# A change to a kernel

A Trainium2 kernel in raw Bass. Each change is traced through the code before it is run; then its result is given, and at the end why.

## The inputs

The reference program's inputs, by name, type and shape:

~~~text
x: float32 [32, 128, 512]
ctx_512: float32 [32, 128, 128]
g_xattn: float32 [1]
g_ffn: float32 [1]
L0_ffn_Wg1: float32 [8, 512]
L0_ffn_Wg2: float32 [8, 8]
L0_ffn_Wup: float32 [8, 256, 512]
L0_ffn_bup: float32 [8, 256]
L0_ffn_Wdown: float32 [8, 512, 256]
L0_ffn_bdown: float32 [8, 512]
~~~

## The kernel

This version passes the check below. Parts that the changes do not touch are left out, as marked.

~~~python
import concourse.bass as bass
from concourse import mybir
from contextlib import ExitStack
F32 = mybir.dt.float32
F32R = mybir.dt.float32r
BF16 = mybir.dt.bfloat16
I32 = mybir.dt.int32
U32 = mybir.dt.uint32
ALU = mybir.AluOpType
ACT = mybir.ActivationFunctionType
X_AXIS = mybir.AxisListType.X
P = 128
B, S, D = 32, 128, 512
KV, G, HD = 8, 4, 16
H = KV * G
E, HE = 8, 256
DC, HC = D // P, HE // P
# ... lines 18 to 42 stand in the diff
def wait(eng, sem, value):
    if not isinstance(value, int) or value > 0:
        eng.wait_ge(sem, value)
def pipeline(eng, step, steps, first, last, unroll):
    for s in range(first):
        step(s, s % unroll)
    with eng.Fori(0, (last - first) // unroll) as i:
        for u in range(unroll):
            step(i * unroll + (first + u), (first + u) % unroll)
# ... lines 52 to 68 stand in the diff
        def sb(name, shape, dt, stack=top):
            return stack.enter_context(nc.sbuf_tensor(name, shape, dt))
        def sem(name):
# ... lines 72 to 83 stand in the diff
        p12 = ExitStack()
# ... lines 85 to 105 stand in the diff
        c_in = [sb(f"c_in{i}", [P, P], F32, p1) for i in range(2)]
        q_perm = sb("q_perm", [P, D], F32, p1)
        q_t = [sb(f"q_t{i}", [P, D], F32, p1) for i in range(RING)]
# ... lines 109 to 111 left out
        slot_i = [sb(f"slot_i{i}", [P, 2], I32, p1) for i in range(RING)]
# ... lines 113 to 115 left out
        z_t = sb("z_t", [P, D], F32, p1)
# ... lines 117 to 123 left out
        before = sb("before", [P, P], BF16, p1)
# ... lines 125 to 146 left out
        pos = sb("pos", [P, E], F32, p1)
# ... lines 148 to 154 left out
        y1 = [sb(f"y1_{i}", [P, D], F32, p23) for i in range(YRING)]
        y2 = [sb(f"y2_{i}", [P, D], F32, p23) for i in range(YRING)]
        coef = [sb(f"coef{i}", [P, B], F32, p23) for i in range(2)]
        rows_all = sb("rows_all", [P, 2 * B], I32, p23)
# ... lines 159 to 165 left out
        y_sb = [sb(f"y_sb{i}", [P, D], F32, p2) for i in range(2)]
        egap = sb("egap", [P, B], F32, p2)
        p2.close()
# ... lines 169 to 177 stand in the diff
        bank_q, bank_a, bank_b, bank_c = (top.enter_context(nc.psum_tensor(f"bank_{n}", [P, 512], F32)) for n in "qabc")
        bank = [s_ps[:, 0:512], s_ps[:, 512:1024], st_ps[:, 0:512], st_ps[:, 512:1024],
                bank_q[:, :], bank_a[:, :], bank_b[:, :], bank_c[:, :]]
        const_ready = sem("const_ready")
# ... lines 182 to 203 left out
        rank_done, pos_done, run_done, slot_done, sloti_done, slotall_done = (
            sem(n) for n in ("rank_done", "pos_done", "run_done", "slot_done", "sloti_done", "slotall_done"))
# ... lines 206 to 213 stand in the diff
            sem(n) for n in ("ft_done", "zh_done", "zl_done", "up_done", "u_done", "tanh_done", "h_done"))
        ht_done, hh_done, hl_done, dn_done, y_done = (sem(n) for n in ("ht_done", "hh_done", "hl_done", "dn_done", "y_done"))
        y_stored = [sem(f"y_stored{i}") for i in range(2)]
        held = [sem(f"held{i}") for i in range(1)]
        y1_loaded = [sem(f"y1_loaded{i}") for i in range(YRING)]
        y2_loaded = [sem(f"y2_loaded{i}") for i in range(YRING)]
# ... lines 220 to 228 stand in the diff
        block = top.enter_context(nc.Block())
        def ring2(b, p, per=16):
            return (b - p) * (per // 2) + per
# ... lines 232 to 234 left out
        def _(sp):
            def step(s, u):
# ... lines 237 to 244 left out
                if valid(b):
                    wait(sp, z_done, b - 1)
                    wait(sp, res_stored[p], ring2(b - 2, p))
                    sp.dma_start(x_res[p][:, :], x_d[bass.ds(b, 1), :, :].rearrange("a s d -> (a s) d")).then_inc(res_loaded[p], 16)
                b = s - O_LOAD
# ... lines 250 to 272 stand in the diff
            sp.wait_ge(v_done, B)
            sp.wait_ge(qt_done, B)
            sp.wait_ge(st_done[1], 2 * B)
            sp.wait_ge(pv_done, 2 * B)
            sp.dma_start(bup[:, :], bup_d.to_broadcast([P, E * HE])).then_inc(bup_loaded, 16)
            sp.dma_start(bdn[:, :], bdn_d.to_broadcast([P, E * D])).then_inc(bdn_loaded, 16)
            for p in range(2):
# ... lines 280 to 285 stand in the diff
                             ).then_inc(r_loaded[m % RRING], 16)
# ... lines 287 to 303 stand in the diff
                sp.dma_start(out_d[m:m + 1, :, :].rearrange("a s d -> (a s) d"), r_in[m % RRING][:, :]
# ... lines 305 to 324 stand in the diff
            def hold(i, n):
                wait(pool, held[i], n)
                g.tensor_tensor(tock[:, i:i + 1], tick[:, :], tick[:, :], ALU.mult).then_inc(held[i], 1)
            g.memset(ident_f[:, :], 0.0).then_inc(const_ready, 1)
            g.memset(ident_b[:, :], 0.0).then_inc(const_ready, 1)
            g.memset(before[:, :], 0.0).then_inc(const_ready, 1)
            g.memset(ones_b[:, :], 1.0).then_inc(const_ready, 1)
# ... lines 332 to 352 stand in the diff
            g.affine_select(out=before[:, :], in_=before[:, :], compare_op=ALU.is_ge, fill=1.0, base=0,
                            pattern=[[-1, P]], channel_multiplier=1).then_inc(const_ready, 1)
# ... lines 355 to 359 left out
            last = g.memset(v_aug[0][:, :].rearrange("p (k c) -> p k c", c=32)[:, :, HD:HD + 1], 1.0)
            for i in range(1, RING):
                last = g.memset(v_aug[i][:, :].rearrange("p (k c) -> p k c", c=32)[:, :, HD:HD + 1], 1.0)
            last.then_inc(const_ready, 1)
            def step(s, u):
# ... lines 365 to 381 left out
                if valid(b7):
                    pool.wait_ge(sloti_done, b7 + 1)
# ... lines 384 to 390 stand in the diff
                    wait(pool, n_done, b0)
# ... lines 392 to 414 stand in the diff
                    pool.wait_ge(r_loaded[n % RRING], 16 * (n // RRING + 1))
# ... lines 416 to 431 stand in the diff
            a = nc.scalar
            act.dma_start(gates_raw[:, 0:1], gx_d.rearrange("(a n) -> a n", a=1).to_broadcast([P, 1])).then_inc(const_dma, 16)
            act.dma_start(gates_raw[:, 1:2], gf_d.rearrange("(a n) -> a n", a=1).to_broadcast([P, 1])).then_inc(const_dma, 16)
# ... lines 435 to 441 stand in the diff
                b1, p1_, r1 = s - O_NORM, (u - O_NORM) % 2, (u - O_NORM) % RING
                b3, p3_ = s - O_ST, (u - O_ST) % 2
                b4 = s - O_OUT
                b5 = s - O_GATE
# ... lines 446 to 487 left out
                    o_out(b4, 1)
# ... lines 489 to 508 stand in the diff
                t, p = s - 3, (u - 3) % 2
                if valid(t, TILES):
# ... lines 511 to 514 left out
                if valid(t, TILES):
                    act.wait_ge(ft_done, t + 1)
# ... lines 517 to 528 stand in the diff
                    act.wait_ge(u_done, t + 1)
# ... lines 530 to 537 left out
            tile_pipeline(act, tile_step)
# ... lines 539 to 545 stand in the diff
            v.tensor_scalar(parity[:, 0:1], parity[:, 1:2], -1.0, 1.0, ALU.mult, ALU.add).then_inc(parity_done, 1)
# ... lines 547 to 564 left out
            def step_of(ins):
                link[0] += 1
                ins.then_inc(tab_step, 1)
# ... lines 568 to 629 stand in the diff
                if n == 0:
                    dve.wait_ge(exp2_done, 1)
                    then(v.tensor_scalar(coef[0][:, :], egap[:, :], 1.0, None, ALU.add))
                if n == 1:
                    then(v.reciprocal(coef[0][:, :], coef[0][:, :]))
                if n == 2:
                    dve.wait_ge(gate_ready, 1)
                    then(v.tensor_scalar(coef[0][:, :], coef[0][:, :], gates[:, 1:2], None, ALU.mult))
                if n == 3:
                    v.tensor_tensor(coef[1][:, :], coef[0][:, :], egap[:, :], ALU.mult).then_inc(coef_step, 1)
            def step(s, u):
# ... lines 641 to 683 left out
                if valid(b5):
                    dve.wait_ge(o_stats, b5 + 1)
# ... lines 686 to 694 stand in the diff
                    dve.wait_ge(lg2_done, b6 + 1)
# ... lines 696 to 739 left out
                if valid(b6):
                    dve.wait_ge(idxf_done, b6 + 1)
                    v.tensor_scalar(m1[p6_][:, :], e_diff[:, 0:E], idxf[:, 0:1], None,
# ... lines 743 to 760 stand in the diff
                t, p = s - 3, (u - 3) % 2
                if valid(t, TILES):
# ... lines 763 to 789 left out
                if valid(t, TILES):
                    dve.wait_ge(tanh_done, t + 1)
# ... lines 792 to 811 stand in the diff
                                       ALU.mult, ALU.add).then_inc(late1, 1)
                dve.wait_ge(late1, i + 1)
                dve.wait_ge(y2_late_in[i], 16)
                v.scalar_tensor_tensor(r_late[i][:, :], y2_late[i][:, :], coef[1][:, m:m + 1], r_late[i][:, :],
                                       ALU.mult, ALU.add).then_inc(late2, 1)
# ... lines 817 to 823 stand in the diff
                b1, p1_ = s - O_NORM, (u - O_NORM) % 2
                b2, r2 = s - O_S, (u - O_S) % RING
                b3, p3_, r3 = s - O_ST, (u - O_ST) % 2, (u - O_ST) % RING
                b4, p4_, r4 = s - O_OUT, (u - O_OUT) % 2, (u - O_OUT) % RING
                b5, q5 = s - O_GATE, (u - O_GATE) % RING
                b6 = s - O_ROUTE
                b7, p7_ = s - O_SLOT, (u - O_SLOT) % 2
                ends = isinstance(s, int)
# ... lines 832 to 921 left out
                if valid(b1):
# ... lines 923 to 933 left out
                    for g_ in range(G):
                        last = t_.transpose(bank_q[:, P * g_:P * g_ + P], q_perm[:, P * g_:P * g_ + P], ident_f[:, :])
                    last.then_inc(qt_done, 1)
                scores(3)
                if valid(b5):
# ... lines 939 to 943 left out
                    for c in range(DC):
                        last = t_.transpose(bank_c[:, P * c:P * c + P], z[q5][:, P * c:P * c + P], ident_f[:, :])
                    last.then_inc(zt_done, 1)
# ... lines 947 to 960 stand in the diff
                t, p, r = s - 1, (u - 1) % 2, (u - 1) % RING
                if valid(t, TILES):
                    pe.wait_ge(tile_loaded[r], ring4(t, r, 16))
                    for c in range(DC):
                        last = t_.transpose(bank[p][:, P * c:P * c + P], z_s[r][:, P * c:P * c + P], ident_f[:, :])
                    last.then_inc(ft_done, 1)
                t, p = s - 3, (u - 3) % 2
                if valid(t, TILES):
                    pe.wait_ge(h_done, t + 1)
                    for c in range(HC):
                        last = t_.transpose(bank[4 + p][:, P * c:P * c + P], t_sb[p][:, P * c:P * c + P], ident_f[:, :])
# ... lines 972 to 1023 left out
~~~

## The check

Each version is built for the chip and then run in the instruction-level simulator with its race detector on. The run must end, and the outputs must be finite and agree with the reference within bounds. A version can fail by a data race, a semaphore race, a deadlock, NaN or inf, wrong values, a read of memory that it has not written, or a refusal by the build. The simulator fills memory that was never written with NaN and refuses most reads of bytes that still belong to an earlier tile.

## Change 1, to the kernel above

~~~diff
--- before.py
+++ after.py
@@ -18,25 +18,35 @@
 PAIRS = KV // 2
 ROWS32 = 2 * HD
 HALF = G * P
-NA = 21
-NB = B - NA
-SPLIT = ((0, NA), (NA, NB))
-REGION = tuple(P + n * S for _, n in SPLIT)
-NTILES = tuple(2 * n + E - 1 for _, n in SPLIT)
-TILE0 = (0, NTILES[0])
-TILES = sum(NTILES)
-ROWS = tuple(E * n for n in REGION)
+SEG = (11, 18, 25, 32)
+GAP = SEG[1] - SEG[0]
+STAGES = len(SEG) + 1
+KNOWN = STAGES - 1
+GROUPS = STAGES * E
+NM = SEG[-2]
+NL = B - NM
+REGION = B * S + P
+ROWS = E * REGION
+TILES = 2 * B + E - 1
+EARLY = 2 * SEG[0] - (E - 1)
+FROM = (0, EARLY, 2 * SEG[0], 2 * SEG[1], 2 * SEG[2])
+CHUNK = 7
+CHUNKS = -(-B // CHUNK)
+CAPMAX = SEG[2]
 WCHUNK = 512
 WCOLS = E * (DC * HE + HC * D)
 DOWN0 = E * DC * HE
 EPS = 1e-5
-TAB0 = 30
+TAB0 = 32
+LOOP1 = 28
 O_LOAD, O_NORM, O_S, O_ST, O_OUT, O_GATE, O_ROUTE, O_SLOT = range(8)
 STEPS = B + O_SLOT
 LOOP0 = 12
 YRING = 3
 RRING = 4
-MIX0 = NTILES[0] + 9
+MIX = ([37 + 13 * i // 10 for i in range(SEG[0])] + [52 + 2 * i for i in range(GAP)]
+       + [66 + 3 * i // 2 for i in range(GAP)])
+TSTEPS = TILES + 5
 RING = 4
 def valid(b, n=B):
     return not isinstance(b, int) or 0 <= b < n
@@ -52,17 +62,15 @@
     for s in range(last, steps):
         step(s, s % unroll)
 def tile_pipeline(eng, step):
-    for s in range(TILES + 4):
+    for s in range(TSTEPS):
         step(s, s % 16, s == 0)
-def split_at(b):
-    return isinstance(b, int) and b >= NA
-def part_of(t):
-    return 1 if isinstance(t, int) and t >= NTILES[0] else 0
 def mixed_at(s):
-    return [m for m in range(NA) if isinstance(s, int) and MIX0 + m * (TILES + 2 - MIX0) // (NA - 1) == s]
+    return [m for m in range(NM) if MIX[m] == s]
+def tiles_through(n):
+    return 2 * n + E - 1
 def block_kernel(nc, x_d, ctx_d, gx_d, gf_d, wg1_d, wg2_d, w_d, bup_d, bdn_d, out_d):
-    slots_d = [nc.dram_tensor(f"slots{i}", (ROWS[i], D), F32, kind="Internal").ap() for i in range(2)]
-    y_d = [nc.dram_tensor(f"expert_out{i}", (NTILES[i] * P, D), F32, kind="Internal").ap() for i in range(2)]
+    slots_d = nc.dram_tensor("slots", (ROWS, D), F32, kind="Internal").ap()
+    y_d = nc.dram_tensor("expert_out", (TILES * P, D), F32, kind="Internal").ap()
     x2_d = nc.dram_tensor("x2_scratch", (B, S, D), F32, kind="Internal").ap()
     top = ExitStack()
     with top:
@@ -72,12 +80,12 @@
             return top.enter_context(nc.semaphore(name))
         slot_all = sb("slot_all", [P, 2 * B], F32)
         gap_all = sb("gap_all", [P, B], F32)
-        run = [sb(f"run{i}", [P, E], F32) for i in range(2)]
-        ebase = [sb(f"ebase{i}", [P, E], F32) for i in range(2)]
+        filled = sb("filled", [P, (B + 1) * E], F32)
+        ends = sb("ends", [P, E], I32)
         tick = sb("tick", [P, 1], F32)
         tock = sb("tock", [P, 3], F32)
         ident_f = sb("ident_f", [P, P], F32)
-        iota_t = sb("iota_t", [P, NTILES[0]], F32)
+        iota_t = sb("iota_t", [P, TILES], F32)
         e_diff = sb("e_diff", [P, E * E], F32)
         gates = sb("gates", [P, 2], F32)
         gates_raw = sb("gates_raw", [P, 2], F32)
@@ -85,21 +93,19 @@
         w_hi = sb("w_hi", [P, WCOLS], F32R, p12)
         w_lo = sb("w_lo", [P, WCOLS], F32R, p12)
         z_s = [sb(f"z_s{i}", [P, D], F32, p12) for i in range(RING)]
-        count = sb("count", [P, E], F32, p12)
-        ntile = sb("ntile", [P, E], F32, p12)
-        tend = sb("tend", [P, E], F32, p12)
-        row0 = sb("row0", [P, E], F32, p12)
-        past = sb("past", [P, NTILES[0] * E], F32, p12)
-        pastw = sb("pastw", [P, NTILES[0] * E], F32, p12)
-        tile_e = sb("tile_e", [P, NTILES[0]], F32, p12)
-        tile_r = sb("tile_r", [P, NTILES[0]], F32, p12)
+        count = sb("count", [P, GROUPS], F32, p12)
+        cap = sb("cap", [P, GROUPS], F32, p12)
+        tend = sb("tend", [P, GROUPS], F32, p12)
+        row0 = sb("row0", [P, GROUPS], F32, p12)
+        drop = sb("drop", [P, GROUPS], F32, p12)
+        first_e = sb("first_e", [P, GROUPS], F32, p12)
+        past = sb("past", [P, 2 * CHUNK * GROUPS], F32, p12)
+        part_r = sb("part_r", [P, TILES], F32, p12)
+        tile_r = sb("tile_r", [P, TILES], F32, p12)
         tab_e = sb("tab_e", [P, TILES], I32, p12)
         tab_r = sb("tab_r", [P, TILES], I32, p12)
         upto = sb("upto", [P, E * E], F32, p12)
-        upton = sb("upton", [P, E * E], F32, p12)
-        live = sb("live", [P, NTILES[0]], F32, p12)
-        drop = sb("drop", [P, E + 1], F32, p12)
-        shift = sb("shift", [P, 2 * NA], F32, p12)
+        shift = sb("shift", [P, 2 * CHUNK], F32, p12)
         p1 = ExitStack()
         wst = sb("wst", [P, WCHUNK], F32, p1)
         x_in = [sb(f"x_in{i}", [P, D], F32, p1) for i in range(2)]
@@ -169,9 +175,9 @@
         p23.close()
         p12.close()
         p3 = ExitStack()
-        r_late = [sb(f"r_late{i}", [P, D], F32, p3) for i in range(NB)]
-        y1_late = [sb(f"y1_late{i}", [P, D], F32, p3) for i in range(NB)]
-        y2_late = [sb(f"y2_late{i}", [P, D], F32, p3) for i in range(NB)]
+        r_late = [sb(f"r_late{i}", [P, D], F32, p3) for i in range(NL)]
+        y1_late = [sb(f"y1_late{i}", [P, D], F32, p3) for i in range(NL)]
+        y2_late = [sb(f"y2_late{i}", [P, D], F32, p3) for i in range(NL)]
         p3.close()
         s_ps = top.enter_context(nc.psum_tensor("s_ps", [P, 2 * HALF], F32))
         st_ps = top.enter_context(nc.psum_tensor("st_ps", [P, 2 * HALF], F32))
@@ -206,8 +212,8 @@
         scattered = [sem(f"scattered{i}") for i in range(RING)]
         phase1_over = sem("phase1_over")
         bup_loaded, bdn_loaded, scatter_over = sem("bup_loaded"), sem("bdn_loaded"), sem("scatter_over")
-        tab_step, pads_done, exp2_done, coef_step, rows_done = (
-            sem(n) for n in ("tab_step", "pads_done", "exp2_done", "coef_step", "rows_done"))
+        tab_step, zero_done, ends_done, pads_done, exp2_done, coef_step, rows_done = (
+            sem(n) for n in ("tab_step", "zero_done", "ends_done", "pads_done", "exp2_done", "coef_step", "rows_done"))
         tab_done = [sem(f"tab_done{i}") for i in range(2)]
         tile_loaded = [sem(f"tile_loaded{i}") for i in range(RING)]
         ft_done, zh_done, zl_done, up_done, u_done, tanh_done, h_done = (
@@ -220,9 +226,9 @@
         r_loaded = [sem(f"r_loaded{i}") for i in range(RRING)]
         mix1, scaled, mix2 = sem("mix1"), sem("scaled"), sem("mix2")
         stored = [sem(f"stored{i}") for i in range(RRING)]
-        y1_late_in = [sem(f"y1_late_in{i}") for i in range(NB)]
-        y2_late_in = [sem(f"y2_late_in{i}") for i in range(NB)]
-        r_late_in = [sem(f"r_late_in{i}") for i in range(NB)]
+        y1_late_in = [sem(f"y1_late_in{i}") for i in range(NL)]
+        y2_late_in = [sem(f"y2_late_in{i}") for i in range(NL)]
+        r_late_in = [sem(f"r_late_in{i}") for i in range(NL)]
         late1, late2, late_out = sem("late1"), sem("late2"), sem("late_out")
         def expert_of(eng, t):
             return eng.value_load(tab_e[0:1, bass.ds(t, 1)], min_val=0, max_val=E - 1)
@@ -250,23 +256,17 @@
                 if valid(b):
                     wait(sp, w_lo_done, b)
                     sp.dma_start(wst[:, :], w_d[bass.ds(b, 1), :, :].rearrange("a p n -> (a p) n")).then_inc(w_loaded, 16)
-                if isinstance(s, int) and s == 2:
-                    sp.wait_ge(const_ready, 24)
-                    for i in range(2):
-                        sp.dma_start(slots_d[i].rearrange("(e r) d -> r e d", e=E)[0:P, :, :],
-                                     z_t[:, :].unsqueeze(1).to_broadcast([P, E, D])).then_inc(pads_done, 16)
                 b, p = s - O_GATE, (u - O_GATE) % 2
                 if valid(b):
                     sp.wait_ge(res_done, b + 1)
                     sp.dma_start(x2_d[bass.ds(b, 1), :, :].rearrange("a s d -> (a s) d"), x_res[p][:, :]).then_inc(res_stored[p], 16)
-            pipeline(sp, step, STEPS, LOOP0, NA + O_SLOT, RING)
-            sp.wait_ge(pads_done, 32)
-            for b in range(NA - RING, NA):
+            pipeline(sp, step, STEPS, LOOP0, LOOP1, RING)
+            for b in range(SEG[0] - RING, SEG[0]):
                 sp.wait_ge(scattered[b % RING], ring4(b, b % RING, 32))
             sp.wait_ge(tab_done[0], 1)
             for t in range(RING):
-                row = sp.value_load(tab_r[0:1, t:t + 1], min_val=0, max_val=ROWS[0] - P)
-                sp.dma_start(z_s[t][:, :], slots_d[0][bass.ds(row, P), :]).then_inc(tile_loaded[t], 16)
+                row = sp.value_load(tab_r[0:1, t:t + 1], min_val=0, max_val=ROWS - P)
+                sp.dma_start(z_s[t][:, :], slots_d[bass.ds(row, P), :]).then_inc(tile_loaded[t], 16)
             sp.wait_ge(w_lo_done, B)
             sp.wait_ge(n_done, B)
             sp.wait_ge(kt_done, B)
@@ -280,6 +280,11 @@
                 sp.wait_ge(res_stored[p], ring2(B - 2 + p, p))
             sp.drain().then_inc(phase1_over, 1)
             sp.wait_ge(phase1_over, 4)
+            sp.wait_ge(ends_done, 1)
+            sp.wait_ge(zero_done, 1)
+            for e in range(E):
+                row = sp.value_load(ends[0:1, e:e + 1], min_val=0, max_val=ROWS - P)
+                sp.dma_start(slots_d[bass.ds(row, P), :], y1[0][:, :]).then_inc(pads_done, 16)
             def load_residual(m):
                 wait(sp, stored[m % RRING], 16 * (m // RRING))
                 sp.dma_start(r_in[m % RRING][:, :], x2_d[m:m + 1, :, :].rearrange("a s d -> (a s) d")
@@ -287,17 +292,16 @@
             def tile_step(s, u, fresh):
                 t, p = s - 4, u % 2
                 if valid(t, TILES):
-                    part = part_of(t)
                     sp.wait_ge(y_done, t + 1)
-                    sp.dma_start(y_d[part][bass.ds((t - TILE0[part]) * P, P), :], y_sb[p][:, :]).then_inc(y_stored[p], 16)
-                if isinstance(s, int) and s >= 40 and s < 40 + RRING:
-                    if s == 40:
+                    sp.dma_start(y_d[t * P:(t + 1) * P, :], y_sb[p][:, :]).then_inc(y_stored[p], 16)
+                if MIX[0] - 8 <= s < MIX[0] - 8 + RRING:
+                    if s == MIX[0] - 8:
                         sp.wait_ge(scatter_over, 1)
-                    load_residual(s - 40)
+                    load_residual(s - (MIX[0] - 8))
                 for m in mixed_at(s - 3):
                     store_mixed(m)
                 for m in mixed_at(s - 4):
-                    if m + RRING < NA:
+                    if m + RRING < NM:
                         load_residual(m + RRING)
             def store_mixed(m):
                 sp.wait_ge(mix2, m + 1)
@@ -305,20 +309,20 @@
                              ).then_inc(stored[m % RRING], 16)
             tile_pipeline(sp, tile_step)
             sp.wait_ge(dn_done, TILES)
-            for i in range(NB):
-                sp.dma_start(r_late[i][:, :], x2_d[NA + i:NA + i + 1, :, :].rearrange("a s d -> (a s) d")
+            for i in range(NL):
+                sp.dma_start(r_late[i][:, :], x2_d[NM + i:NM + i + 1, :, :].rearrange("a s d -> (a s) d")
                              ).then_inc(r_late_in[i], 16)
-            for s in (TILES + 4, TILES + 5):
+            for s in range(TSTEPS, TSTEPS + 4):
                 for m in mixed_at(s - 3):
                     store_mixed(m)
-            for i in range(NB):
+            for i in range(NL):
                 sp.wait_ge(late2, i + 1)
-                sp.dma_start(out_d[NA + i:NA + i + 1, :, :].rearrange("a s d -> (a s) d"), r_late[i][:, :]
+                sp.dma_start(out_d[NM + i:NM + i + 1, :, :].rearrange("a s d -> (a s) d"), r_late[i][:, :]
                              ).then_inc(late_out, 16)
             for q in range(RRING):
-                last = NA - 1 - (NA - 1 - q) % RRING
+                last = NM - 1 - (NM - 1 - q) % RRING
                 sp.wait_ge(stored[q], 16 * (last // RRING + 1))
-            sp.wait_ge(late_out, 16 * NB)
+            sp.wait_ge(late_out, 16 * NL)
         @block.gpsimd
         def _(pool):
             g = nc.gpsimd
@@ -332,21 +336,17 @@
             g.memset(minus_half[:, :], -0.5).then_inc(const_ready, 1)
             g.memset(eps[:, :], EPS).then_inc(const_ready, 1)
             g.memset(tick[:, :], 1.0).then_inc(const_ready, 1)
-            g.memset(z_t[:, :], 0.0).then_inc(const_ready, 1)
             for i in range(RING):
                 g.memset(v_aug[i][:, :], 0.0).then_inc(const_ready, 1)
             g.memset(nm_parts[:, :], 0.0).then_inc(const_ready, 1)
             g.memset(tooth[:, :], 1.0).then_inc(const_ready, 1)
-            for i in range(2):
-                g.iota(ebase[i][:, :], [[REGION[i], E]], base=P, channel_multiplier=0,
-                       allow_small_or_imprecise_dtypes=True).then_inc(const_ready, 1)
-                g.iota(run[i][:, :], [[REGION[i], E]], base=P, channel_multiplier=0,
-                       allow_small_or_imprecise_dtypes=True).then_inc(const_ready, 1)
-            g.iota(iota_t[:, :], [[1, NTILES[0]]], base=0, channel_multiplier=0,
+            g.iota(filled[:, 0:E], [[REGION, E]], base=0, channel_multiplier=0,
+                   allow_small_or_imprecise_dtypes=True).then_inc(const_ready, 1)
+            g.iota(iota_t[:, :], [[1, TILES]], base=0, channel_multiplier=0,
                    allow_small_or_imprecise_dtypes=True).then_inc(const_ready, 1)
             g.iota(e_diff[:, :], [[-1, E], [1, E]], base=0, channel_multiplier=0,
                    allow_small_or_imprecise_dtypes=True).then_inc(const_ready, 1)
-            pool.wait_ge(const_ready, 20)
+            pool.wait_ge(const_ready, 16)
             for m in (ident_f, ident_b):
                 g.affine_select(out=m[:, :], in_=m[:, :], compare_op=ALU.not_equal, fill=1.0, base=0,
                                 pattern=[[-1, P]], channel_multiplier=1).then_inc(const_ready, 1)
@@ -384,7 +384,7 @@
                     hold(0, b7)
                     for j in range(2):
                         g.indirect_dma_start(
-                            out=slots_d[int(split_at(b7))], out_offset=bass.IndirectOffsetOnAxis(ap=slot_i[q7][:, j:j + 1], axis=0),
+                            out=slots_d, out_offset=bass.IndirectOffsetOnAxis(ap=slot_i[q7][:, j:j + 1], axis=0),
                             in_=z[q7][:, :], in_offset=None).then_inc(scattered[q7], 16)
                 if valid(b0):
                     pool.wait_ge(n_mv, b0 + 1)
@@ -392,23 +392,29 @@
                     g.tensor_tensor(ve_n[:, :], mv_n[:, 1:2], eps[:, :], ALU.add).then_inc(n_ve, 1)
                     pool.wait_ge(n_ve, b0 + 1)
                     g.tensor_tensor(rs_n[:, :], ve_n[:, :], minus_half[:, :], ALU.pow).then_inc(n_rs, 1)
-            pipeline(pool, step, STEPS, LOOP0, NA + O_SLOT, RING)
+            pipeline(pool, step, STEPS, LOOP0, LOOP1, RING)
             for q in range(RING):
                 pool.wait_ge(scattered[q], ring4(B - RING + q, q, 32))
             pool.drain().then_inc(scatter_over, 1)
-            pool.wait_ge(rows_done, 1)
-            for p in range(2):
-                last = NTILES[0] - 1 - (NTILES[0] - 1 - p) % 2
-                pool.wait_ge(y_stored[p], ring2(last, p))
+            pool.wait_ge(phase1_over, 4)
+            g.memset(y1[0][:, :], 0.0).then_inc(zero_done, 1)
+            pool.wait_ge(pads_done, 16 * E)
+            def stored_through(n):
+                for p in range(2):
+                    pool.wait_ge(y_stored[p], ring2(n - 1 - (n - 1 - p) % 2, p))
             def gather(m):
                 for j, (y, done, read) in enumerate(((y2, y2_loaded, mix1), (y1, y1_loaded, mix2))):
                     wait(pool, read, m - YRING + 1)
-                    g.indirect_dma_start(out=y[m % YRING][:, :], out_offset=None, in_=y_d[0],
+                    g.indirect_dma_start(out=y[m % YRING][:, :], out_offset=None, in_=y_d,
                                          in_offset=bass.IndirectOffsetOnAxis(
                                              ap=rows_all[:, 2 * m + 1 - j:2 * m + 2 - j], axis=0)
                                          ).then_inc(done[m % YRING], 16)
-            for m in range(NA + YRING - 1):
-                if m < NA:
+            for m in range(NM + YRING - 1):
+                if m < NM:
+                    pool.wait_ge(rows_done, m // CHUNK + 1)
+                    for first, n in zip((0,) + SEG, SEG):
+                        if m == first:
+                            stored_through(tiles_through(n))
                     gather(m)
                 n = m - YRING + 1
                 if n >= 0:
@@ -416,16 +422,14 @@
                     pool.wait_ge(mix1, n + 1)
                     g.tensor_tensor(r_in[n % RRING][:, :], r_in[n % RRING][:, :], y1[n % YRING][:, :],
                                     ALU.add).then_inc(mix2, 1)
-            pool.wait_ge(rows_done, 2)
+            pool.wait_ge(rows_done, CHUNKS)
             pool.wait_ge(dn_done, TILES)
-            for p in range(2):
-                last = TILES - 1 - (TILES - 1 - p) % 2
-                pool.wait_ge(y_stored[p], ring2(last, p))
-            for i in range(NB):
+            stored_through(TILES)
+            for i in range(NL):
                 for j, (y, done) in enumerate(((y1_late, y1_late_in), (y2_late, y2_late_in))):
-                    g.indirect_dma_start(out=y[i][:, :], out_offset=None, in_=y_d[1],
+                    g.indirect_dma_start(out=y[i][:, :], out_offset=None, in_=y_d,
                                          in_offset=bass.IndirectOffsetOnAxis(
-                                             ap=rows_all[:, 2 * (NA + i) + j:2 * (NA + i) + j + 1], axis=0)
+                                             ap=rows_all[:, 2 * (NM + i) + j:2 * (NM + i) + j + 1], axis=0)
                                          ).then_inc(done[i], 16)
         @block.scalar
         def _(act):
@@ -435,7 +439,7 @@
             act.dma_start(wg1[:, :], wg1_d).then_inc(const_dma, 16)
             act.dma_start(wg2[:, :], wg2_d).then_inc(const_dma, 16)
             act.wait_ge(const_dma, 64)
-            act.wait_ge(const_ready, 24)
+            act.wait_ge(const_ready, 20)
             a.activation(gates[:, :], gates_raw[:, :], ACT.Tanh).then_inc(gate_ready, 1)
             act.wait_ge(gate_ready, 1)
             def step(s, u):
@@ -489,20 +493,18 @@
                 if valid(b3):
                     exps(b3, 0, 1)
                 if valid(b5):
-                    if isinstance(b5, int) and b5 == 0:
-                        act.wait_ge(pads_done, 32)
                     act.wait_ge(zt_done, b5 + 1)
                     wait(act, lg1_done, b5)
                     a.activation(z_t[:, :], bank_c[:, :], ACT.Copy).then_inc(zt_copied, 1)
                 if valid(s):
                     act.wait_ge(w_loaded, 16 * (s + 1))
                     a.activation(w_hi[:, bass.ds(s * WCHUNK, WCHUNK)], wst[:, :], ACT.Copy).then_inc(w_hi_done, 1)
-            pipeline(act, step, STEPS, LOOP0, NA + O_SLOT, RING)
+            pipeline(act, step, STEPS, LOOP0, LOOP1, RING)
             act.wait_ge(gap_done, B)
             act.drain().then_inc(phase1_over, 1)
             act.wait_ge(phase1_over, 4)
             act.wait_ge(tab_done[0], 2)
-            for b in range(NA - RING, NA):
+            for b in range(SEG[0] - RING, SEG[0]):
                 act.wait_ge(scattered[b % RING], ring4(b, b % RING, 32))
             a.activation(egap[:, :], gap_all[:, :], ACT.Exp).then_inc(exp2_done, 1)
             def tile_step(s, u, fresh):
@@ -517,12 +519,13 @@
                     wait(act, up_done, t - 1)
                     a.activation(zh[p][:, :], bank[p][:, :], ACT.Copy).then_inc(zh_done, 1)
                     if t + RING < TILES:
-                        n, part = t + RING, part_of(t + RING)
-                        if n == NTILES[0]:
+                        n = t + RING
+                        if n == EARLY:
                             act.wait_ge(tab_done[1], 1)
                             act.wait_ge(scatter_over, 1)
-                        row = act.value_load(tab_r[0:1, n:n + 1], min_val=0, max_val=ROWS[part] - P)
-                        act.dma_start(z_s[n % RING][:, :], slots_d[part][bass.ds(row, P), :]
+                            act.wait_ge(pads_done, 16 * E)
+                        row = act.value_load(tab_r[0:1, n:n + 1], min_val=0, max_val=ROWS - P)
+                        act.dma_start(z_s[n % RING][:, :], slots_d[bass.ds(row, P), :]
                                       ).then_inc(tile_loaded[n % RING], 16)
                 t, p = s - 2, (u - 2) % 2
                 if valid(t, TILES):
@@ -539,7 +542,7 @@
         @block.vector
         def _(dve):
             v = nc.vector
-            dve.wait_ge(const_ready, 24)
+            dve.wait_ge(const_ready, 20)
             dve.wait_ge(parity_done, 2)
             v.tensor_reduce(parity[:, 1:2], tooth[:, :], X_AXIS, ALU.add).then_inc(parity_done, 1)
             dve.wait_ge(parity_done, 3)
@@ -568,62 +571,139 @@
             def then(ins):
                 step_of(ins)
                 dve.wait_ge(tab_step, link[0])
-            def tables(part, n):
-                first, nb = SPLIT[part]
-                nt, t0 = NTILES[part], TILE0[part]
-                cols = slice(2 * first, 2 * (first + nb))
-                ov = past[:, 0:E * nb].rearrange("p (e i) -> p e i", e=E)
-                un = upton[:, :].rearrange("p (e i) -> p e i", e=E)
-                pv_ = past[:, 0:nt * E].rearrange("p (t e) -> p t e", e=E)
-                pw_ = pastw[:, 0:nt * E].rearrange("p (t e) -> p t e", e=E)
-                bv = pastw[:, 0:2 * nb * E].rearrange("p (n e) -> p n e", e=E)
+            def groups(t, lo, hi):
+                return t[:, lo * E:hi * E].rearrange("p (j e) -> p j e", e=E)
+            def spread(n):
+                return filled[:, 0:E].unsqueeze(1).to_broadcast([P, n, E])
+            def tiles_of(lo, hi):
+                cells = past[:, 0:(hi - lo) * E * CAPMAX].rearrange("p (g i) -> p g i", i=CAPMAX)
+                then(v.scalar_tensor_tensor(
+                    cells, count[:, lo * E:hi * E].unsqueeze(2).to_broadcast([P, (hi - lo) * E, CAPMAX]), 1.0 / P,
+                    iota_t[:, 0:CAPMAX].unsqueeze(1).to_broadcast([P, (hi - lo) * E, CAPMAX]), ALU.mult, ALU.is_gt))
+                then(v.tensor_reduce(cap[:, lo * E:hi * E], cells, X_AXIS, ALU.add))
+            def ends_of(lo, hi):
+                cells = past[:, 0:(hi - lo) * E * E].rearrange("p (j e i) -> p j e i", e=E, i=E)
+                then(v.tensor_tensor(
+                    cells, upto[:, :].rearrange("p (e i) -> p e i", e=E).unsqueeze(1).to_broadcast([P, hi - lo, E, E]),
+                    groups(count, lo, hi).unsqueeze(2).to_broadcast([P, hi - lo, E, E]), ALU.mult))
+                return cells
+            def counted(n):
                 if n == 0:
-                    dve.wait_ge(run_done, first + nb)
-                    step_of(v.tensor_tensor(count[:, :], run[part][:, :], ebase[part][:, :], ALU.subtract))
-                    then(v.tensor_scalar(upto[:, :], e_diff[:, :], 0.0, None, ALU.is_le))
+                    dve.wait_ge(run_done, SEG[2])
+                    step_of(v.tensor_scalar(upto[:, :], e_diff[:, :], 0.0, None, ALU.is_le))
+                    step_of(v.scalar_tensor_tensor(count[:, 0:E], filled[:, SEG[0] * E:(SEG[0] + 1) * E], float(1 - P),
+                                                   filled[:, 0:E], ALU.add, ALU.subtract))
+                    then(v.tensor_tensor(
+                        groups(count, 1, KNOWN),
+                        filled[:, SEG[0] * E:(SEG[0] + 3 * GAP) * E].rearrange("p (j n) -> p j n", j=3)[:, :, 0:E],
+                        spread(3), ALU.subtract))
                 if n == 1:
-                    then(v.scalar_tensor_tensor(ov, count[:, :].unsqueeze(2).to_broadcast([P, E, nb]), 1.0 / P,
-                                                iota_t[:, 0:nb].unsqueeze(1).to_broadcast([P, E, nb]),
+                    tiles_of(0, 2)
+                if n == 2:
+                    tiles_of(2, KNOWN)
+                if n == 3:
+                    step_of(v.tensor_copy(count[:, 0:E], cap[:, 0:E]))
+                    then(v.tensor_tensor(count[:, E:KNOWN * E], cap[:, E:KNOWN * E], cap[:, 0:(KNOWN - 1) * E],
+                                         ALU.subtract))
+                if n == 4:
+                    ends_of(0, KNOWN)
+                if n == 5:
+                    then(v.tensor_reduce(groups(tend, 0, KNOWN), past[:, 0:KNOWN * E * E].rearrange(
+                        "p (j e i) -> p j e i", e=E, i=E), X_AXIS, ALU.add))
+                if 6 <= n < 6 + KNOWN - 1:
+                    carried(n - 5)
+                if n == 9:
+                    then(v.tensor_tensor(row0[:, 0:KNOWN * E], cap[:, 0:KNOWN * E], tend[:, 0:KNOWN * E], ALU.subtract))
+                    then(v.scalar_tensor_tensor(groups(row0, 0, KNOWN), groups(row0, 0, KNOWN), float(P), spread(KNOWN),
+                                                ALU.mult, ALU.add))
+                if n == 10:
+                    then(v.tensor_tensor(drop[:, 0:KNOWN * E - 1], row0[:, 1:KNOWN * E], row0[:, 0:KNOWN * E - 1],
+                                         ALU.subtract))
+            def carried(j):
+                then(v.tensor_scalar(tend[:, j * E:(j + 1) * E], tend[:, j * E:(j + 1) * E], tend[:, j * E - 1:j * E],
+                                     None, ALU.add))
+            def stage_rows(j, n):
+                lo, hi = max(j * E - 1, 0), j * E + E - 1
+                nt = TILES - FROM[j]
+                cells = past[:, 0:nt * (hi - lo)].rearrange("p (t g) -> p t g", t=nt)
+                if n == 0:
+                    then(v.tensor_tensor(cells, iota_t[:, FROM[j]:TILES].unsqueeze(2).to_broadcast([P, nt, hi - lo]),
+                                         tend[:, lo:hi].unsqueeze(1).to_broadcast([P, nt, hi - lo]), ALU.is_ge))
+                if n == 1:
+                    then(v.tensor_tensor(cells, cells, drop[:, lo:hi].unsqueeze(1).to_broadcast([P, nt, hi - lo]),
+                                         ALU.mult))
+                if n == 2:
+                    then(v.tensor_reduce(part_r[:, FROM[j]:TILES], cells, X_AXIS, ALU.add))
+                    if j == 0:
+                        then(v.scalar_tensor_tensor(tile_r[:, :], iota_t[:, :], float(P), part_r[:, :], ALU.mult,
+                                                    ALU.add))
+                    else:
+                        then(v.tensor_tensor(tile_r[:, FROM[j]:TILES], tile_r[:, FROM[j]:TILES],
+                                             part_r[:, FROM[j]:TILES], ALU.add))
+            def entries(i, n):
+                lo, hi = ((0, EARLY), (EARLY, TILES))[i]
+                cells = past[:, 0:(hi - lo) * (E - 1)].rearrange("p (t e) -> p t e", e=E - 1)
+                spare = past[:, (hi - lo) * (E - 1):(hi - lo) * E]
+                if n == 0:
+                    if i == 0:
+                        then(v.tensor_scalar(part_r[:, lo:hi], tile_r[:, lo:hi], row0[:, 0:1], None, ALU.add))
+                    else:
+                        then(v.tensor_scalar(spare, iota_t[:, lo:hi], tend[:, GROUPS - 1:GROUPS], None,
+                                             ALU.is_lt))
+                        then(v.scalar_tensor_tensor(part_r[:, lo:hi], tile_r[:, lo:hi], row0[:, 0:1], spare,
+                                                    ALU.add, ALU.mult))
+                if n == 1:
+                    v.tensor_copy(tab_r[:, lo:hi], part_r[:, lo:hi]).then_inc(tab_done[i], 1)
+                    then(v.tensor_tensor(cells, part_r[:, lo:hi].unsqueeze(2).to_broadcast([P, hi - lo, E - 1]),
+                                         filled[:, 1:E].unsqueeze(1).to_broadcast([P, hi - lo, E - 1]), ALU.is_ge))
+                if n == 2:
+                    then(v.tensor_reduce(spare, cells, X_AXIS, ALU.add))
+                    v.tensor_copy(tab_e[:, lo:hi], spare).then_inc(tab_done[i], 1)
+            def last_counted(n):
+                at = slice(KNOWN * E, GROUPS)
+                if n == 0:
+                    then(v.tensor_tensor(count[:, at], filled[:, B * E:(B + 1) * E], filled[:, 0:E], ALU.subtract))
+                if n == 1:
+                    cells = past[:, 0:E * B].rearrange("p (g i) -> p g i", i=B)
+                    then(v.scalar_tensor_tensor(cells, count[:, at].unsqueeze(2).to_broadcast([P, E, B]), 1.0 / P,
+                                                iota_t[:, 0:B].unsqueeze(1).to_broadcast([P, E, B]),
                                                 ALU.mult, ALU.is_gt))
+                    then(v.tensor_reduce(cap[:, at], cells, X_AXIS, ALU.add))
                 if n == 2:
-                    then(v.tensor_reduce(ntile[:, :], ov, X_AXIS, ALU.add))
+                    then(v.tensor_tensor(count[:, at], cap[:, at], cap[:, (KNOWN - 1) * E:KNOWN * E], ALU.subtract))
+                    cells = ends_of(KNOWN, STAGES)
+                    then(v.tensor_reduce(groups(tend, KNOWN, STAGES), cells, X_AXIS, ALU.add))
                 if n == 3:
-                    step_of(v.memset(drop[:, E:E + 1], 0.0))
-                    then(v.tensor_tensor(un, upto[:, :].rearrange("p (e i) -> p e i", e=E),
-                                         ntile[:, :].unsqueeze(1).to_broadcast([P, E, E]), ALU.mult))
+                    carried(KNOWN)
+                    then(v.tensor_tensor(row0[:, at], cap[:, at], tend[:, at], ALU.subtract))
                 if n == 4:
-                    then(v.tensor_reduce(tend[:, :], un, X_AXIS, ALU.add))
-                    then(v.scalar_tensor_tensor(row0[:, :], tend[:, :], float(-P), run[part][:, :], ALU.mult, ALU.add))
-                if n == 5:
-                    step_of(v.tensor_copy(drop[:, 0:1], row0[:, 0:1]))
-                    then(v.tensor_tensor(drop[:, 1:E], row0[:, 1:E], row0[:, 0:E - 1], ALU.subtract))
-                if n == 6:
-                    then(v.tensor_tensor(pv_, iota_t[:, 0:nt].unsqueeze(2).to_broadcast([P, nt, E]),
-                                         tend[:, :].unsqueeze(1).to_broadcast([P, nt, E]), ALU.is_ge))
-                if n == 7:
-                    then(v.tensor_tensor(pw_, pv_, drop[:, 1:E + 1].unsqueeze(1).to_broadcast([P, nt, E]), ALU.mult))
-                if n == 8:
-                    then(v.tensor_reduce(tile_e[:, 0:nt], pv_, X_AXIS, ALU.add))
-                if n == 9:
-                    step_of(v.tensor_scalar(live[:, 0:nt], tile_e[:, 0:nt], float(E), None, ALU.is_lt))
-                    then(v.tensor_reduce(tile_r[:, 0:nt], pw_, X_AXIS, ALU.add))
-                if n == 10:
-                    then(v.scalar_tensor_tensor(tile_r[:, 0:nt], iota_t[:, 0:nt], float(P), tile_r[:, 0:nt],
-                                                ALU.mult, ALU.add))
-                if n == 11:
-                    v.scalar_tensor_tensor(tab_r[:, t0:t0 + nt], tile_r[:, 0:nt], row0[:, 0:1], live[:, 0:nt], ALU.add,
-                                           ALU.mult).then_inc(tab_done[part], 1)
-                    v.tensor_scalar(tab_e[:, t0:t0 + nt], tile_e[:, 0:nt], float(E - 1), None,
-                                    ALU.min).then_inc(tab_done[part], 1)
-                if n == 12:
-                    dve.wait_ge(slotall_done, first + nb)
-                    then(v.tensor_tensor(bv, slot_all[:, cols].unsqueeze(2).to_broadcast([P, 2 * nb, E]),
-                                         ebase[part][:, :].unsqueeze(1).to_broadcast([P, 2 * nb, E]), ALU.is_ge))
-                if n == 13:
-                    then(v.tensor_tensor(bv, bv, drop[:, 0:E].unsqueeze(1).to_broadcast([P, 2 * nb, E]), ALU.mult))
-                if n == 14:
-                    then(v.tensor_reduce(shift[:, 0:2 * nb], bv, X_AXIS, ALU.add))
-                if n == 15:
+                    then(v.scalar_tensor_tensor(row0[:, at], row0[:, at], float(P), filled[:, 0:E], ALU.mult, ALU.add))
+                    then(v.tensor_tensor(drop[:, KNOWN * E - 1:GROUPS - 1], row0[:, KNOWN * E:GROUPS],
+                                         row0[:, KNOWN * E - 1:GROUPS - 1], ALU.subtract))
+            def by_expert(n):
+                if n == 0:
+                    step_of(v.tensor_copy(first_e[:, :].rearrange("p (e j) -> p e j", e=E)[:, :, 0], filled[:, 0:E]))
+                    step_of(v.scalar_tensor_tensor(
+                        first_e[:, :].rearrange("p (e j) -> p j e", e=E)[:, 1:STAGES, :], groups(cap, 0, KNOWN), float(P),
+                        spread(KNOWN), ALU.mult, ALU.add))
+                    then(v.tensor_copy(past[:, 0:GROUPS].rearrange("p (e j) -> p j e", e=E), groups(row0, 0, STAGES)))
+                if n == 1:
+                    step_of(v.tensor_copy(drop[:, 0:1], past[:, 0:1]))
+                    then(v.tensor_tensor(drop[:, 1:GROUPS], past[:, 1:GROUPS], past[:, 0:GROUPS - 1], ALU.subtract))
+            def rows_of(i, n):
+                nb = min(CHUNK, B - i * CHUNK)
+                cols = slice(2 * CHUNK * i, 2 * (CHUNK * i + nb))
+                cells = past[:, 0:2 * nb * GROUPS].rearrange("p (n g) -> p n g", g=GROUPS)
+                if n == 0:
+                    if i == 0:
+                        dve.wait_ge(slotall_done, B)
+                    then(v.tensor_tensor(cells, slot_all[:, cols].unsqueeze(2).to_broadcast([P, 2 * nb, GROUPS]),
+                                         first_e[:, :].unsqueeze(1).to_broadcast([P, 2 * nb, GROUPS]), ALU.is_ge))
+                if n == 1:
+                    then(v.tensor_tensor(cells, cells, drop[:, :].unsqueeze(1).to_broadcast([P, 2 * nb, GROUPS]),
+                                         ALU.mult))
+                if n == 2:
+                    then(v.tensor_reduce(shift[:, 0:2 * nb], cells, X_AXIS, ALU.add))
                     v.tensor_tensor(rows_all[:, cols], slot_all[:, cols], shift[:, 0:2 * nb],
                                     ALU.subtract).then_inc(rows_done, 1)
             def weights_of_choices(n):
@@ -686,9 +766,9 @@
                 if valid(b7):
                     dve.wait_ge(rank_done, b7 + 1)
                     wait(dve, run_done, b7)
-                    so_far = run[int(split_at(b7))][:, :]
-                    v.tensor_tensor(pos[:, :], bank_b[:, 0:E], so_far, ALU.add).then_inc(pos_done, 1)
-                    v.tensor_tensor(so_far, so_far, bank_b[:, E:2 * E], ALU.add).then_inc(run_done, 1)
+                    v.tensor_tensor(pos[:, :], bank_b[:, 0:E], filled[:, bass.ds(b7 * E, E)], ALU.add).then_inc(pos_done, 1)
+                    v.tensor_tensor(filled[:, bass.ds(b7 * E + E, E)], filled[:, bass.ds(b7 * E, E)],
+                                    bank_b[:, E:2 * E], ALU.add).then_inc(run_done, 1)
                 if valid(b5):
                     v.bn_aggr(mv_o[:, :], st_o[:, :]).then_inc(o_mv, 1)
                 if valid(b6):
@@ -743,18 +823,28 @@
                                     ALU.is_equal).then_inc(masks_done, 1)
                     v.tensor_scalar(m2[p6_][:, :], e_diff[:, 0:E], idxf[:, 1:2], None,
                                     ALU.is_equal).then_inc(masks_done, 1)
-                if isinstance(s, int) and s >= TAB0:
-                    for n in range(3 * (s - TAB0), min(3 * (s - TAB0) + 3, 15)):
-                        tables(0, n)
-            pipeline(dve, step, STEPS, LOOP0, NA + O_SLOT, RING)
+                if isinstance(s, int) and TAB0 <= s < TAB0 + 4:
+                    for n in range(3 * (s - TAB0), min(3 * (s - TAB0) + 3, 11)):
+                        counted(n)
+                if isinstance(s, int) and s == TAB0 + 4:
+                    for n in range(3):
+                        stage_rows(0, n)
+                    for n in range(3):
+                        entries(0, n)
+                if isinstance(s, int) and s == TAB0 + 5:
+                    for j in range(1, KNOWN):
+                        for n in range(3):
+                            stage_rows(j, n)
+            pipeline(dve, step, STEPS, LOOP0, LOOP1, RING)
             dve.wait_ge(run_done, B)
+            v.tensor_copy(ends[:, :], filled[:, B * E:(B + 1) * E]).then_inc(ends_done, 1)
             dve.wait_ge(w_lo_done, B)
             dve.drain().then_inc(phase1_over, 1)
             dve.wait_ge(phase1_over, 4)
             dve.wait_ge(tab_done[0], 2)
             expert = {}
             def tile_step(s, u, fresh):
-                if s - 2 == NTILES[0]:
+                if s - 2 == EARLY:
                     dve.wait_ge(tab_done[1], 2)
                 if valid(s - 2, TILES):
                     expert[s - 2] = expert_of(dve, s - 2)
@@ -792,20 +882,26 @@
                     wait(dve, ht_done, t - 1)
                     v.scalar_tensor_tensor(t_sb[p][:, :], t_sb[p][:, :], 1.0, u_sb[p][:, :], ALU.add,
                                            ALU.mult).then_inc(h_done, 1)
-                if s == 6:
-                    tables(0, 15)
-                if 8 <= s < 12:
-                    weights_of_choices(s - 8)
-                if 14 <= s < 30:
-                    tables(1, s - 14)
+                if 0 <= s < 5:
+                    last_counted(s)
+                if 5 <= s < 8:
+                    stage_rows(KNOWN, s - 5)
+                if 8 <= s < 11:
+                    entries(1, s - 8)
+                if 11 <= s < 13:
+                    by_expert(s - 11)
+                if 13 <= s < 13 + 3 * CHUNKS:
+                    rows_of((s - 13) // 3, (s - 13) % 3)
+                if 28 <= s < 32:
+                    weights_of_choices(s - 28)
                 for m in mixed_at(s - 1):
                     dve.wait_ge(scaled, m + 1)
                     dve.wait_ge(y1_loaded[m % YRING], 16 * (m // YRING + 1))
                     v.scalar_tensor_tensor(y1[m % YRING][:, :], y1[m % YRING][:, :], coef[0][:, m:m + 1],
                                            y2[m % YRING][:, :], ALU.mult, ALU.add).then_inc(mix1, 1)
             tile_pipeline(dve, tile_step)
-            for i in range(NB):
-                m = NA + i
+            for i in range(NL):
+                m = NM + i
                 dve.wait_ge(r_late_in[i], 16)
                 dve.wait_ge(y1_late_in[i], 16)
                 v.scalar_tensor_tensor(r_late[i][:, :], y1_late[i][:, :], coef[0][:, m:m + 1], r_late[i][:, :],
@@ -817,7 +913,7 @@
         @block.tensor
         def _(pe):
             t_ = nc.tensor
-            pe.wait_ge(const_ready, 24)
+            pe.wait_ge(const_ready, 20)
             pe.wait_ge(const_dma, 64)
             pe.wait_ge(pick_done, 2)
             def step(s, u):
@@ -947,14 +1043,14 @@
                 if valid(b4):
                     pe.wait_ge(att_done, 2 * b4 + 1)
                     rows_back(b4, 1)
-            pipeline(pe, step, STEPS, LOOP0, NA + O_SLOT, RING)
+            pipeline(pe, step, STEPS, LOOP0, LOOP1, RING)
             pe.drain().then_inc(phase1_over, 1)
             pe.wait_ge(phase1_over, 4)
             pe.wait_ge(tab_done[0], 2)
             expert = [None, None]
             def tile_step(s, u, fresh):
                 expert[1] = expert[0]
-                if isinstance(s, int) and s - 2 == NTILES[0]:
+                if isinstance(s, int) and s - 2 == EARLY:
                     pe.wait_ge(tab_done[1], 2)
                 if valid(s - 2, TILES):
                     expert[0] = expert_of(pe, s - 2)
~~~

### Trace

1. Hunks in order.
- Constants: `SEG`, `STAGES`, `REGION`, `TILES`, `EARLY`, `FROM`, `MIX`, `TSTEPS`, `LOOP1` replace the two-part split.
- Helpers: `tile_pipeline` runs `range(TSTEPS)`, `mixed_at` looks up `MIX`, and `slots_d` and `y_d` become single DRAM tensors.
- SBUF: `filled`, `ends`, `cap`, `first_e`, `past` and `part_r` replace `run`, `ebase`, `pastw` and others. The late buffers go from `NB` to `NL`.
- Semaphores: `zero_done` and `ends_done` are new.
- Sync: the pad stores move after phase 1, and the store and residual schedules change.
- Pool: fewer constants, a zeroing of `y1[0]`, staged gather waits.
- Scalar: the `pads_done` wait goes, and late tile loads start at `EARLY`.
- Vector: new table functions, a `filled` history, new step slots. Tensor: only a wait value, `LOOP1` and `EARLY`.

2. Numbers. GAP = 7, STAGES = 5, KNOWN = 4, GROUPS = 40, NM = 25, NL = 7. REGION = 4224, ROWS = 33792, TILES = 64 + 7 = 71, EARLY = 15. FROM = (0, 15, 22, 36, 50), CHUNKS = 5, TSTEPS = 76. The phase 1 loop keeps its bounds, because `LOOP1` = 28 equals the old 21 + 7.

3. Do the `const_ready` counts still meet? One `z_t` memset goes and four iotas become one, so 20 falls to 16. The later four increments (two identities, `before`, the last `v_aug`) bring 24 down to 20. Every printed wait says 16 or 20.

4. Who writes `z_t` now? The removed memset served only the removed pad stores. The printed writer is the Copy from `bank_c` after `zt_done`. The removed `pads_done` wait guarded those same stores, so nothing is orphaned.

5. `filled`: batch b7 reads block b7 after `wait(dve, run_done, b7)` and writes block b7 + 1. Block 0 comes from the iota. The last write is block 32, columns 256 to 263, and the width is 33 * 8 = 264. It fits.

6. Is `counted(0)` early? At s = 32, b7 = 25, and `run_done` is asked for 25, which covers block 25. The three-way rearrange of columns 88 to 255 picks blocks 11, 18 and 25. Adding 1 - P before the ceiling gives a floor for stage 0. The floors sum to at least 22 - 7 = 15 full tiles, so tiles 0 to 14 hold only rows of batches 0 to 10, and both loaders wait on those scatters.

7. `past` holds 560 columns. Uses are 400 in `tiles_of`, 256 in `ends_of`, 71 * 7 = 497 in `stage_rows(0)`, 56 * 8 = 448 for j = 1, 448 in `entries(1)` and 14 * 40 = 560 in `rows_of`. All fit. Dependent operations pass through `then`, which waits on `tab_step`.

8. Are the tables right? A tile's row is base + (cap - tend + t) * P, built from the `drop` differences. Stage j takes drops 8j-1 to 8j+6, and `FROM[j]` is no larger than the smallest possible end of the preceding stage. `by_expert` reorders the same rows expert by expert, with threshold base + cap * P of the preceding stage. Equal thresholds both fire and leave the later stage's value, which is correct.

9. Pads. `ends` can reach 7 * 4224 + 4096 = 33664 = ROWS - P, inside the load bound. `zero_done` follows all scatter waits and `phase1_over` 4, so the `y1[0]` memset lands in freed space and the pad stores follow every scatter. Pool waits for `pads_done` 128 before a gather overwrites `y1[0]`. Tiles from 15 on wait for `scatter_over` and `pads_done`.

10. Could the single DRAM tensors race? Early tile loads run beside scatters of later batches, and gathers beside stores of later tiles. By the row arithmetic the rows are disjoint: gather m = 0 needs tiles below `tiles_through(11)` = 29, m = 11 below 43, m = 18 below 57, and each has its `stored_through`. A detector that takes an indirect access as the whole tensor would object. The printed lines do not settle this, so it stays a possibility.

11. Do the mixes fit the step range? `MIX` for m = 0 to 10 is 37, 38, 39, 40, 42, 43, 44, 46, 47, 48, 50. For m = 11 to 17 it is 52 to 64 by twos. For m = 18 to 24 it is 66 + 3i//2 = 66, 67, 69, 70, 72, 73, 75. That makes 25 entries.
First trip: the vector engine runs `for m in mixed_at(s - 1)` and takes m = 0 at s = 38. Middle: m = 11 at s = 53, after tile 42 is stored at sync step 46. Last: m = 24 has MIX = 75 and needs s = 76. `for s in range(TSTEPS)` stops at s = 75, where `mixed_at(74)` is empty. m = 23 (73) ran at s = 74.

12. Is m = 24 picked up after the loop? The printed vector code after `tile_pipeline(dve, tile_step)` goes straight to `for i in range(NL)`, which increments only `late1` and `late2`. The only printed increment of `mix1` is inside `tile_step`, so it ends at 24. The old schedule ended at TILES + 2 with the last step at TILES + 3, which just fitted. Here the last mix is TILES + 4, and the last step is also TILES + 4.

13. Who needs the 25th increment? Pool runs m to 26, so n reaches 24 and executes `pool.wait_ge(mix1, n + 1)` with 25. It never passes. Sync's extra range 76 to 79 does reach `mixed_at(75)` at s = 78 and calls `store_mixed(24)`, waiting for `mix2` 25, which pool would have to give. The pool's late gathers sit behind its stuck wait, so `y1_late_in` never rises and the vector engine hangs at its first late batch too.

14. Remaining places. Residual m = 24 is loaded at s = MIX[20] + 4 = 73, in range. `rows_done` reaches 5 by s = 27, and `coef` is finished at s = 31, before the first mix at 37. Scalar's mix lines are left out, but no scalar placement supplies a `mix1` increment.

15. Weighing. The missing vector mix for m = 24 hangs on every schedule. The DRAM overlap of step 10 would be met earlier, but only under a coarse detector, and the rows are disjoint. The forecast is a deadlock near the end, with pool waiting for `mix1` 25.

Verdict before the run: it deadlocks (chance of passing: 3 in 100).

### Result

The version deadlocked.

~~~text
DeadlockException: Deadlock detected!
simulate(): machine quiescent with 7 timeline(s) still parked — deadlock:
  The program has branches, so an instruction said to be still to come may never run.
  Core 0: PL is stuck at I-1717 (TensorTensor, kernel.py:423): mix1 (Sem211) is 24 and must be >= 25. Everything found on this core that adds to it has run; DVE I-8404 (TensorScalarPtr, kernel.py:900) is the last in program order.
  Core 0: ACT is stuck at I-16691 (EventSemaphore, just after kernel.py:539): barrier_Pool_Activation_PE_DVE_SP_release (Sem97) is 0 and must be >= 1. PL I-16700 (EventSemaphore) would add 4, but comes 34 instructions after I-1717, where PL is stuck.
  Core 0: PE is stuck at I-16693 (EventSemaphore, just after kernel.py:1090): barrier_Pool_Activation_PE_DVE_SP_release (Sem97) is 0 and must be >= 1. PL I-16700 (EventSemaphore) would add 4, but comes 34 instructions after I-1717, where PL is stuck.
  Core 0: SP is stuck at I-804 (DMACopy, kernel.py:308): mix2 (Sem213) is 24 and must be >= 25. PL I-1717 (TensorTensor, kernel.py:423) would add 1, but PL is stuck at it.
  Core 0: DVE is stuck at I-8407 (TensorScalarPtr, kernel.py:907): y1_late_in0 (Sem218) is 0 and must be >= 16. PL I-1724 (DMACopy, kernel.py:430) would add 16, but comes 4 instructions after I-1717, where PL is stuck.
~~~

## Trying a fix

Steps 11 to 13 found this fault. PL's wait at kernel.py:423 for `mix1` 25, against 24, is the missing vector mix for m = 24; SP's `mix2` 24 and DVE's `y1_late_in0` 0 follow from it. A repair must make step 76 run; `TSTEPS` supplies it for every engine that runs `tile_pipeline`.

~~~diff
--- before.py
+++ after.py
@@ -47,5 +47,5 @@
 MIX = ([37 + 13 * i // 10 for i in range(SEG[0])] + [52 + 2 * i for i in range(GAP)]
        + [66 + 3 * i // 2 for i in range(GAP)])
-TSTEPS = TILES + 5
+TSTEPS = TILES + 6
 RING = 4
 def valid(b, n=B):
~~~

With `TSTEPS` = 77 the vector engine runs s = 76, where `mixed_at(75)` gives m = 24 and `mix1` reaches 25. Tile work there stays off, since 76 - 4 = 72 is not below 71. Sync's extra range, 77 to 80, still stores m = 24 at s = 78. The risks are the left-out scalar lines, which likely supply `scaled` 25, and a fault that the deadlock hid in the late batches or in the final values. The change should pass. Chance of passing: 90 in 100.

The patched version passed the check.

The run confirms that the extra step ends the hang and that no second fault follows in the simulator; the patched version was not run on a chip. The patch cures the fault and gives up no part of the change. "A repair must make step 76 run" is too strong: a last `MIX` entry of 74, or a mix after the loop, could also supply the increment. The forecast's "likely" on `scaled` 25 rested on left-out scalar lines; the run bears it out.

## Why change 1 failed

The deciding rule is that a wait passes only when enough increments are issued; it comes from the code and the message. The passing kernel before the change placed its last mix at TILES + 2 and ran steps up to TILES + 3, so the vector engine's offset of one just fitted. The Trainium skill's page on debugging hangs lists unsatisfiable semaphore waits as a cause of hangs, so a chip would hang too (not run).

The trace in hindsight. The forecast before the first run was right, and steps 11 to 13 decided it. Step 14 leans on left-out scalar lines; the message shows ACT past its work at the barrier, and the patched version passes. Step 10's doubt is settled for this check: the patched version still scatters to whole `slots_d` and gathers from whole `y_d`, and no race was reported.

To carry over. When a schedule or the number of steps changes, add each engine's own offset to the last entry and compare it with the last step that engine's loop runs, then look for a tail that drains the remainder.
